# A change to a kernel

A Trainium2 kernel in raw Bass. Each change is traced through the code before it is run; then its result is given, and at the end why.

## The inputs

From the reference program:

~~~python
kernel_name = 'mk_xattn_ffn_d1_seqx_r8_d8fa98'
~~~

The reference program's inputs, by name, type and shape:

~~~text
x: float32 [32, 64, 512]
ctx_4096: float32 [32, 64, 512]
L0_xattn_Wq: float32 [512, 512]
L0_xattn_bq: float32 [512]
L0_xattn_Wk: float32 [512, 512]
L0_xattn_bk: float32 [512]
L0_xattn_Wv: float32 [512, 512]
L0_xattn_bv: float32 [512]
L0_xattn_interference: float32 [16, 4, 4]
L0_xattn_amp: float32 [1]
L0_xattn_Wo: float32 [512, 512]
L0_xattn_bo: float32 [512]
L0_ffn_qweight_gu: uint32 [64, 2752]
L0_ffn_qzeros_gu: uint32 [4, 344]
L0_ffn_scales_gu: float32 [4, 2752]
L0_ffn_g_idx_gu: int32 [512]
L0_ffn_qweight_down: uint32 [172, 512]
L0_ffn_qzeros_down: uint32 [10, 64]
L0_ffn_scales_down: float32 [10, 512]
L0_ffn_g_idx_down: int32 [1376]
~~~

## The kernel

This version passes the check below. Parts that the changes do not touch are left out, as marked.

~~~python
import math
from contextlib import ExitStack
import concourse.bass as bass
from concourse import mybir
P = 128
F32 = mybir.dt.float32
F16 = mybir.dt.float16
BF16 = mybir.dt.bfloat16
I32 = mybir.dt.int32
U32 = mybir.dt.uint32
ALU = mybir.AluOpType
ACT = mybir.ActivationFunctionType
AX_X = mybir.AxisListType.X
ABSMAX = bass.bass_isa.ReduceOp.absmax
BATCH, SEQ, DM = 32, 64, 512
HEADS, SUP, DK = 16, 4, 8
INTER, GROUPS_GU, GROUPS_D = 1376, 4, 10
EPS = 1e-5
KB = DM // P
TOK = 256
TILES = TOK // P
NCHUNK = BATCH * SEQ // TOK
NB = TOK // SEQ
# ... lines 24 to 27 left out
VCOLS = 2 * DK + 1
# ... lines 29 to 31 left out
TOP = 14
# ... lines 33 to 39 left out
PRE, EACH, TAIL = (24, 24), (24, 6, 18, 24), (12, 16, 14, 18)
BUDGET = list(PRE) + list(EACH) * NB + list(TAIL)
SLICES = len(BUDGET)
ENDS = [sum(BUDGET[:k + 1]) for k in range(SLICES)]
assert ENDS[-1] == FFN_UNITS
IN_BATCH = [[len(PRE) + len(EACH) * b + j for j in range(len(EACH))] for b in range(NB)]
AT_TAIL = [len(PRE) + len(EACH) * NB + j for j in range(len(TAIL))]
WORDER = (1, 2, 0, 3)
GU_COLS = [(h * INTER + c0, n) for h in range(2) for c0, n in ((0, 512), (512, 512), (1024, INTER - 1024))]
PIECES = [[(kb, False, c0, n) for c0, n in GU_COLS[3 * h:3 * h + 3]] for kb in range(KB) for h in range(2)]
PIECES += [[(fb, True, 0, DM) for fb in range(f0, min(f0 + 2, FB))] for f0 in range(0, FB, 2)]
# ... lines 51 to 61 stand in the diff
    if isinstance(value, int) and value <= 0:
        return
    engine.wait_ge(semaphore, value)
def build(nc, x, ctx_in, Wq, bq, Wk, bk, Wv, bv, interference, amp, Wo, bo,
          qw_gu, qz_gu, sc_gu, gi_gu, qw_d, qz_d, sc_d, gi_d, out):
    with ExitStack() as stack:
        def sb(name, shape, dt):
            return stack.enter_context(nc.sbuf_tensor(name, shape, dt))
        def sem(name):
            return stack.enter_context(nc.semaphore(name))
        WT = sb("WT", [P, 4, 2, KB, DM], F16)
        WGU = sb("WGU", [P, 2, KB, 2 * INTER], F16)
        WD = sb("WD", [P, 2, FB, DM], F16)
        ident = sb("ident", [P, P], F32)
# ... lines 76 to 82 stand in the diff
        stats = sb("stats", [P, 4, 6], F32)
        mv = sb("mv", [P, 4, 2], F32)
# ... lines 85 to 92 left out
        at = [0]
# ... lines 94 to 101 left out
        cin = carve(4096, F32).rearrange("p (t n) -> p t n", t=TILES)
# ... lines 103 to 124 left out
            def take(nbytes, dt):
                pos[0] += nbytes
                return carve(nbytes, dt, pos[0] - nbytes)
            return take, pos
        take, pos = carver(setup_at)
        wraw_all = take(32768, F32).rearrange("p (w g n) -> p w g n", w=4, g=KB)
        wraw = [wraw_all[:, i] for i in (2, 1, 0, 3)]
        tmat = take(2048, F32).rearrange("p (g n) -> p g n", g=KB)
# ... lines 133 to 141 stand in the diff
        wint = [take(DM * 4, U32) for _ in range(2)]
        wbf = [take(DM * 2, BF16) for _ in range(2)]
        dq = [take(DM * 4, F32) for _ in range(4)]
        hot_gu = take(DM * 2, BF16)
        hot_d = take(INTER * 2, BF16)
        sc3_d = take(DM * 2, BF16)
        z_d = take(DM * 2, BF16)
        WD_f = WD[:, :, :, :].rearrange("p s f n -> p (s f n)").bitcast(F32)
        WGU_f = WGU[:, :, :, :].rearrange("p s f n -> p (s f n)").bitcast(F32)
        def words(base, start, n):
            assert start + n <= base.shape[1]
# ... lines 153 to 167 stand in the diff
        AB, JB, GB, UB = bank[0:4], bank[4:6], bank[6], bank[7]
        MX = maxima[:, 0, 0:11]
# ... lines 170 to 172 left out
        SC = small[:, 42:53]
        IV = small[:, 53:64]
        KQ, KK, KV, KSM, KWO, KTANH, KH, KY = (small[:, 64 + i:65 + i] for i in range(8))
# ... lines 176 to 179 left out
        BQR = small[:, 84:92]
# ... lines 181 to 196 stand in the diff
            "t_hi", "t_lo", "qk_evicted", "qm_ready", "v_evicted", "v_hi", "v_lo",
# ... lines 198 to 203 left out
        x_d, c_d, y_d = tile_rows(x), tile_rows(ctx_in), tile_rows(out)
        def ap(base, part, nparts, off, dims):
            a = base[part:part + nparts]
            return bass.AP(a.tensor, a.offset + off, [list(a.ap[0])] + [list(d) for d in dims])
# ... lines 208 to 218 left out
        def v_dmas(e, c, first):
# ... lines 220 to 223 left out
            for bb in range(2):
                for q in range(2):
                    e.dma_start(ap(vv, 64 * q, 64, (2 * bb + q) * row, [(4 * row, 2), (1, row)]),
# ... lines 227 to 232 stand in the diff
                e.wait_ge(S["xln_ready"], 2 * c + 2)
                e.dma_start(xin, x_d[c + 1]).then_inc(S["x_loaded"], 16)
# ... lines 235 to 243 stand in the diff
                    e.wait_ge(S[f"y_stored{t}"], 16 * c)
# ... lines 245 to 253 left out
        def sync_setup(e):
            e.dma_start(inter_all, interference.rearrange("h i j -> (h i j)").partition_broadcast(P)).then_inc(S["const_loaded"], 16)
            e.dma_start(AMP, amp.partition_broadcast(P)).then_inc(S["const_loaded"], 16)
# ... lines 257 to 280 stand in the diff
            dst = qw_st[i % 2]
            if is_gu(i):
                e.dma_start(dst[:, 0:INTER],
                            bass.AP(qw_gu.tensor, qw_gu.offset + (i // 2) * 16 * 2 * INTER + (i % 2) * INTER,
                                    [[2 * INTER, 16], [0, 8], [1, INTER]])
                            ).then_inc(S[f"qw_loaded{i % 2}"], 16)
                return
            for k, (fb, _, _, _) in enumerate(PIECES[i]):
                m = width(fb)
                e.dma_start(dst[0:m, k * DM:(k + 1) * DM],
                            bass.AP(qw_d.tensor, qw_d.offset + fb * 16 * DM, [[DM, m // 8], [0, 8], [1, DM]])
                            ).then_inc(S[f"qw_loaded{i % 2}"], 16)
# ... lines 293 to 324 stand in the diff
            _, (blk, down, c0, cols) = DQ_UNITS[n]
# ... lines 326 to 344 stand in the diff
            e.wait_ge(ready, count)
            t = int(name[-1])
            for kb in range(KB):
                mm = e.transpose(tb[:, kb * P:(kb + 1) * P], src[:, t, kb * P:(kb + 1) * P], ident[:, :])
            mm.then_inc(S["tr_done"], 1)
# ... lines 350 to 410 left out
        def pe_chunk(e, c, first=False, last=False):
            f = None if first else c - 1
            ffn = iter(()) if first else pe_ffn(e, f)
# ... lines 414 to 421 stand in the diff
                    if cost is None:
# ... lines 423 to 443 stand in the diff
                    pe_transpose_tile(e, c, f"x2T{i}", xln, S["x2ln_ready"], 2 * (c - 1) + i + 1)
# ... lines 445 to 454 left out
            for b in range(NB):
# ... lines 456 to 460 left out
                pe_turn_max(e, c, b)
# ... lines 462 to 470 stand in the diff
            pe_values(e, c, SLOTS // 2 - 2)
# ... lines 472 to 568 left out
        def ffn_slots():
# ... lines 570 to 576 left out
            where = lambda x: min(k for k in range(SLICES) if ENDS[k] > x - 1e-6)
# ... lines 578 to 608 stand in the diff
            _, (blk, down, c0, cols) = DQ_UNITS[n]
            m = width(blk) if down else P
            dst = WD[0:m, 0, blk, :] if down else WGU[:, 0, blk, c0:c0 + cols]
            e.wait_ge(S["d_w"], n + 1)
            e.activation(dst, dq[n % 4][0:m, 0:cols], ACT.Copy).then_inc(S["d_hi"], 1)
        def act_dequant_scaled(e, n):
            if not 0 <= n < ND:
# ... lines 616 to 637 stand in the diff
                reached(e, S["p_lo"], SLOTS * c - 3 + G)
# ... lines 639 to 651 left out
        def act_ffn(e, f, slot):
            for u in range(UNITS):
                blocks = min(2, FB - 2 * u)
                m, cols = width(2 * u), blocks * TOK
                if G_AT[u] == slot:
# ... lines 657 to 659 left out
                    e.activation(hbuf[0:m, u % 2, 0:cols], GB[0:m, 0:cols], ACT.Tanh,
                                 scale=KTANH[0:m]).then_inc(S["tanh_done"], 1)
                if U_AT[u] + 1 == slot:
                    e.wait_ge(S["h_ready"], UNITS * f + u + 1)
                    e.activation(hT[0:m, 0, 2 * u:2 * u + blocks, :].rearrange("p a t -> p (a t)"),
# ... lines 665 to 672 stand in the diff
            e.wait_ge(S["nm_turned"], NB * c + b + 1)
            e.activation(nmT[:, :], AB[0][:, 0:P], ACT.Copy).then_inc(S["nm_ready"], 1)
# ... lines 675 to 684 left out
        def act_v_hi(e, c):
            for t in range(TILES):
                e.wait_ge(S["v_evicted"], 2 * c + t + 1)
                reached(e, S["v_stacked"], 64 * c)
                e.activation(ap(vsb[:, t], 0, P, 0, [(VROW, HEADS), (HEADS * VROW, 2), (1, 16)]),
                             pring[:, 2 + t, :].rearrange("p (h q n) -> p h q n", h=HEADS, q=2), ACT.Copy).then_inc(S["v_hi"], 1)
        def act_chunk(e, c, first=False, last=False):
# ... lines 692 to 707 stand in the diff
            if not first:
# ... lines 709 to 741 left out
        def link(e, ins):
            n_setup[0] += 1
            ins.then_inc(S["dve_setup"], 1)
# ... lines 745 to 750 stand in the diff
            e.tensor_scalar(smalli[:, 1:2], smalli[:, 0:1], 7, 2, ALU.bitwise_and, ALU.logical_shift_left)
# ... lines 752 to 755 left out
            e.tensor_copy(GM, smalli[:, 5:6]).then_inc(S["gm_ready"], 1)
# ... lines 757 to 761 left out
            e.tensor_scalar(sel[:, :, :].rearrange("p i n -> p (i n)"), pring[:, 0, :], KEY, None,
                            ALU.is_equal).then_inc(S["sel_ready"], 1)
            e.memset(nmf[:, :, :], 0.0)
# ... lines 765 to 770 stand in the diff
            link(e, e.tensor_scalar(own, own, T3, None, ALU.is_equal))
            e.wait_ge(S["const_loaded"], 16 * 5)
# ... lines 773 to 784 left out
            ins.then_inc(S["t_ready"], 1)
# ... lines 786 to 817 stand in the diff
# ... lines 818 to 847 left out
            for w, kw in enumerate((KQ, KK)):
                for v in range(2):
                    mk = MASK[:, 2 * w + v:2 * w + v + 1]
                    e.tensor_tensor(KMASK[:, 2 * w + v:2 * w + v + 1], kw, mk, ALU.mult)
# ... lines 852 to 860 stand in the diff
                ins = e.memset(vsb[:, t, :, :, 34:36], 0.0)
            link(e, ins)
        def dve_wlo(e, i):
# ... lines 864 to 878 stand in the diff
            i, (blk, down, c0, cols) = DQ_UNITS[n]
            m = width(blk) if down else P
            if n == units_before(i):
                earlier = sum(piece_loads(k) for k in range(i % 2, i + 1, 2))
                e.wait_ge(S[f"qw_loaded{i % 2}"], 16 * earlier)
            reached(e, S["d_conv"], n - 1)
            at_col = (blk % 2) * DM if down else c0 % INTER
            e.tensor_scalar(wint[n % 2][0:m, 0:cols], qw_st[i % 2][0:m, at_col:at_col + cols],
                            smalli[0:m, 1:2].bitcast(U32), 15,
                            ALU.logical_shift_right, ALU.bitwise_and).then_inc(S["d_int"], 1)
        def dve_dequant_w(e, n):
            if not 0 <= n < ND:
                return
            _, (blk, down, c0, cols) = DQ_UNITS[n]
# ... lines 893 to 899 stand in the diff
# ... lines 900 to 928 left out
        def dve_ffn(e, f, slot):
# ... lines 930 to 940 left out
            for t in range(TILES):
                if D_AT[t] == slot:
# ... lines 943 to 945 left out
# ... lines 946 to 954 stand in the diff
# ... lines 955 to 976 left out
        def dve_chunk(e, c, first=False, last=False):
# ... lines 978 to 980 left out
# ... lines 981 to 986 stand in the diff
            if first:
# ... lines 988 to 995 stand in the diff
# ... lines 996 to 1002 left out
            for b in range(NB):
# ... lines 1004 to 1009 left out
                for name in EXTRAS[b][0]:
# ... lines 1011 to 1019 stand in the diff
# ... lines 1020 to 1045 left out
        def pool_link(e, ins):
            n_pool[0] += 1
            ins.then_inc(S["pool_setup"], 1)
            e.wait_ge(S["pool_setup"], n_pool[0])
        n_pool = [0]
        def pool_setup(e):
# ... lines 1052 to 1058 left out
            e.affine_select(out=ident[:, :], in_=ident[:, :], compare_op=ALU.not_equal, fill=1.0, base=0,
                            pattern=[[-1, P]], channel_multiplier=1).then_inc(S["pool_const"], 1)
            v = maskm.rearrange("p (a m d) -> p a m d", a=4, m=4)
            pat = [[-32, 4], [0, 4], [-4, 8]]
            pool_link(e, e.affine_select(out=v, in_=v, compare_op=ALU.is_ge, fill=0.0, base=0, pattern=pat,
# ... lines 1064 to 1098 stand in the diff
            _, (blk, down, c0, cols) = DQ_UNITS[n]
            m = width(blk) if down else P
            hi, lo = ((WD[0:m, i, blk, :] if down else WGU[:, i, blk, c0:c0 + cols]) for i in range(2))
            e.wait_ge(S["d_hi"], n + 1)
            e.tensor_tensor(lo, dq[n % 4][0:m, 0:cols], hi, ALU.subtract).then_inc(S["d_lo"], 1)
# ... lines 1104 to 1108 left out
        def pool_xres(e, c):
            for t in range(TILES):
                e.tensor_tensor(xres[:, t, :], xin[:, t, :], bo_row[:, :], ALU.add).then_inc(S["xres_ready"], 1)
        def pool_ffn(e, f, slot):
            for u in range(UNITS):
                if U_AT[u] + 1 == slot:
# ... lines 1115 to 1117 left out
                    e.wait_ge(S["h_hi"], UNITS * f + u + 1)
# ... lines 1119 to 1126 stand in the diff
            a = s % 4
# ... lines 1128 to 1133 stand in the diff
                slot = IN_BATCH[b]
# ... lines 1135 to 1225 left out
~~~

## The check

Each version is built for the chip and then run in the instruction-level simulator with its race detector on. The run must end, and the outputs must be finite and agree with the reference within bounds. A version can fail by a data race, a semaphore race, a deadlock, NaN or inf, wrong values, a read of memory that it has not written, or a refusal by the build. The simulator fills memory that was never written with NaN and refuses most reads of bytes that still belong to an earlier tile.

## Change 1, to the kernel above

~~~diff
--- before.py
+++ after.py
@@ -51,11 +51,18 @@
 DQ_UNITS = [(i, unit) for i, piece in enumerate(PIECES) for unit in piece]
 ND = len(DQ_UNITS)
 PARTS = 3
-TICKS = ND + 3
-FIRST_SLOT = 2
-TICK_ENDS = [0] * FIRST_SLOT + [TICKS * (k + 1) // (SLICES - FIRST_SLOT) for k in range(SLICES - FIRST_SLOT)]
-def ticks(slot):
-    return range(TICK_ENDS[slot - 1] if slot else 0, TICK_ENDS[slot])
+TICKS = ND + 5
+PLACES = ["tables", "bias", "fold0", "fold1", "fold2", "fold3", "ctx2", "ctx4", "ctx6", "ctx8", "scales", "w0", "w1",
+          "keys", "values"] + list(range(SLICES))
+TICKS_AT = {"tables": 2, "bias": 2, "fold0": 2, "fold1": 2, "fold2": 2, "fold3": 2, "ctx2": 1, "ctx4": 1, "ctx6": 1,
+            "ctx8": 1, "scales": 2, "w0": 2, "w1": 2, "keys": 2, "values": 2}
+BATCH_TICKS = [slot[j] for slot in IN_BATCH for j in (0, 2, 3)] + AT_TAIL[:2]
+assert sum(TICKS_AT.values()) + len(BATCH_TICKS) == TICKS
+TICKS_AT.update((k, 1) for k in BATCH_TICKS)
+TWO_PAIRS = sum(TICKS_AT[p] for p in PLACES[:PLACES.index("values") + 1]) - 2
+def ticks(place):
+    before = sum(TICKS_AT.get(p, 0) for p in PLACES[:PLACES.index(place)])
+    return range(before, before + TICKS_AT.get(place, 0))
 def width(block):
     return min(P, INTER - P * block)
 def reached(engine, semaphore, value):
@@ -76,7 +83,7 @@
         ident16 = sb("ident16", [P, P], BF16)
         bv_row = sb("bv_row", [P, DM], F32)
         bo_row = sb("bo_row", [P, DM], F32)
-        small = sb("small", [P, 124], F32)
+        small = sb("small", [P, 140], F32)
         maxima = sb("maxima", [P, 2, 12], F32)
         smalli = sb("smalli", [P, 8], I32)
         bqk = sb("bqk", [P, 2, KB], F32)
@@ -133,9 +140,13 @@
         maskm = take(512, F32)
         iv = take(64, F32)
         eye4 = take(16, F32)
+        early = [take(2048, F32) for _ in range(KB)]
+        bvx = take(2048, F32)
+        inter_all, inter_own, own = early[0][:, 0:HEADS * SUP * SUP], early[0][:, 256:512], early[1][:, 0:4 * SUP]
+        zraw_d = early[1][:, 4 * SUP:4 * SUP + DM // 8].bitcast(U32)
+        zint_d, scd = early[2].bitcast(U32), early[3]
+        rest_d = take(2048, F32)
         wop = [take(2048, F32) for _ in range(KB)]
-        bvx = take(2048, F32)
-        inter_all, inter_own, own = wop[0][:, 0:HEADS * SUP * SUP], wop[1][:, 0:HEADS * SUP * SUP], wop[2][:, 0:4 * SUP]
         take, pos = carver(max(pos[0], body0_end))
         PIECE = INTER * 4
         qw_st = [take(PIECE, U32) for _ in range(2)]
@@ -153,15 +164,15 @@
             return base[:, start:start + n]
         sc3_gu = words(WD_f, 0, INTER).bitcast(BF16)
         z_gu = words(WD_f, INTER, INTER).bitcast(BF16)
-        scgu = words(WD_f, 2 * INTER, 2 * INTER)
+        gidx_d, hot_f = words(WD_f, 2 * INTER, INTER), words(WD_f, 3 * INTER, INTER)
         o = [0]
         def temp(n):
             o[0] += n
             return words(WGU_f, o[0] - n, n)
-        rest_gu, rest_d, scd = temp(2 * INTER), temp(DM), temp(DM)
-        zint = temp(2 * INTER).bitcast(U32)
-        zraw_gu, zraw_d = temp(2 * INTER // 8).bitcast(U32), temp(DM // 8).bitcast(U32)
-        gidx_gu, gidx_d, hot_f = temp(DM), temp(INTER), temp(INTER)
+        SCW, ZW = 2 * INTER * GROUPS_GU // P, 2 * INTER // 64
+        scw, restw, sc3w = temp(SCW), temp(SCW), temp(PARTS * SCW // 2 + 1)[:, 0:PARTS * SCW // 2].bitcast(BF16).rearrange("p (i n) -> p i n", i=PARTS)
+        zraww, zintw, zw = temp(ZW).bitcast(U32), temp(8 * ZW).bitcast(U32), temp(4 * ZW).bitcast(BF16)
+        gidx_gu, hot_fg, hot_gg = temp(DM), temp(DM), temp(DM)
         cmax_st = WT[:, :, :, :, :].rearrange("p w s k n -> p (w s k n)").bitcast(F32).rearrange(
             "p (c n) -> p c n", c=NCHUNK)
         bank = [stack.enter_context(nc.psum_tensor(f"bank{i}", [P, 512], F32)) for i in range(8)]
@@ -181,16 +192,18 @@
         MXC = small[:, 92:92 + NCHUNK]
         KMASK = small[:, 104:108]
         BMASK = small[:, 108:124].rearrange("p (w v k) -> p w v k", w=2, v=2)
+        MXQ, MRQ, BDQ, SCQ = (small[:, 124 + 2 * i:126 + 2 * i] for i in range(4))
         GM = small[:, 100:101]
         KEY = small[:, 101:102]
         LIFT = small[:, 102:103]
         S = {n: sem(n) for n in (
             *(f"w_loaded{w}" for w in range(4)), *(f"ctxm_loaded{c}" for c in range(NCHUNK)),
-            "const_loaded", "bo_loaded", "sc_loaded", "gi_loaded", "z_loaded", "qw_loaded0", "qw_loaded1",
+            "const_loaded", "bo_loaded", "sc_loaded", "gi_loaded", "gid_loaded", "z_loaded", "qw_loaded0", "qw_loaded1",
             "pool_const", "pool_iv", "pool_setup", "dve_setup", "gm_ready", "ident16_ready", "vv_zeroed", "sc_zeroed",
             "t_ready", "wmax_done", "wo_permuted", "fold_done", "fold_evicted", "bias_done", "bias_evicted",
             "max_ready", "max_all", "scale_ready", "whi_done", "wlo_done",
-            "sc_high", "sc_rest", "hot_ready", "z_ready",
+            "scw_loaded", "zw_loaded", "wide_ready", "zwide_ready", "sc_table", "z_table", "maxq_ready", "maxq_all", "scq_ready",
+            "sc_high", "sc_rest", "hot_ready", "hotd_ready", "zd_ready",
             "d_int", "d_conv", "d_gathered", "d_scaled", "d_w", "d_hi", "d_lo",
             "x_loaded", "ctx_loaded", "v_stacked", "y_stored0", "y_stored1",
             "tr_done", "proj_done", "s_done", "pv_done", "wo_done", "g_done", "u_done", "d_done",
@@ -227,6 +240,7 @@
                                 ap(vsb, 64 * bb, 64, q * row, [(2 * row, 2), (1, row)])).then_inc(S["v_stacked"], 16)
         def sync_chunk(e, c, first=False):
             if first:
+                load_next_piece(e, 8)
                 load_ctx(e, 1)
             if not is_last(c):
                 e.wait_ge(S["xres_ready"], 2 * c + 2)
@@ -235,9 +249,8 @@
             reached(e, S["pv_done"], SLOTS * c)
             v_dmas(e, c, first)
             if first:
-                for i in range(2, len(PIECES)):
-                    e.wait_ge(S["d_int"], units_before(i - 1))
-                    load_piece(e, i)
+                for i in range(9, len(PIECES)):
+                    load_next_piece(e, i)
             else:
                 store(e, c - 1)
                 for t in range(TILES):
@@ -257,24 +270,47 @@
             for i, b in enumerate((bq, bk)):
                 e.dma_start(BQR[:, 4 * i:4 * i + 4], b.rearrange("(g p) -> p g", p=P), allow_slow_non_contiguous=True).then_inc(S["const_loaded"], 16)
             e.dma_start(bv_row[:, 0:KB], bv.rearrange("(g p) -> p g", p=P), allow_slow_non_contiguous=True).then_inc(S["const_loaded"], 16)
-            e.dma_start(zraw_gu[0:GROUPS_GU, :], qz_gu).then_inc(S["z_loaded"], 16)
+            e.dma_start(scw, sc_gu.rearrange("g (r n) -> (g r) n", r=32)).then_inc(S["scw_loaded"], 16)
+            e.dma_start(zraww[0:32, :], qz_gu.rearrange("g (r n) -> (g r) n", r=8)).then_inc(S["zw_loaded"], 16)
+            e.dma_start(gidx_gu[0:96, :].bitcast(I32), gi_gu.partition_broadcast(96)).then_inc(S["gi_loaded"], 16)
             e.dma_start(zraw_d[0:GROUPS_D, :], qz_d).then_inc(S["z_loaded"], 16)
-            for w in WORDER:
-                e.dma_start(wraw[w], (Wq, Wk, Wv, Wo)[w].rearrange("(g p) n -> p g n", p=P)).then_inc(S[f"w_loaded{w}"], 16)
-                if w == WORDER[0]:
-                    e.dma_start(gidx_gu[0:96, :].bitcast(I32), gi_gu.partition_broadcast(96)).then_inc(S["gi_loaded"], 16)
-                    e.dma_start(gidx_d[0:96, :].bitcast(I32), gi_d.partition_broadcast(96)).then_inc(S["gi_loaded"], 16)
             e.wait_ge(S["sc_zeroed"], 1)
             for i in range(PARTS):
-                e.dma_start(scgu[32 * i:32 * i + GROUPS_GU, :], sc_gu).then_inc(S["sc_loaded"], 16)
                 e.dma_start(scd[32 * i:32 * i + GROUPS_D, :], sc_d).then_inc(S["sc_loaded"], 16)
-            for c in range(NCHUNK):
-                e.dma_start(cmax_st[:, c].rearrange("p (t n) -> p t n", t=TILES), c_d[c]).then_inc(S[f"ctxm_loaded{c}"], 16)
+            load_piece(e, 0)
+            load_w(e, 1)
+            e.dma_start(gidx_d[0:96, :].bitcast(I32), gi_d.partition_broadcast(96)).then_inc(S["gid_loaded"], 16)
+            load_piece(e, 1)
+            e.wait_ge(S["sc_zeroed"], 2)
+            e.wait_ge(S["wide_ready"], 1)
+            for i in range(PARTS):
+                for g in range(GROUPS_GU):
+                    e.dma_start(sc3_gu[32 * i + g:32 * i + g + 1, :], sc3w[32 * g:32 * g + 32, i, :]).then_inc(S["sc_table"], 16)
+            e.wait_ge(S["zwide_ready"], 1)
+            for g in range(GROUPS_GU):
+                e.dma_start(z_gu[g:g + 1, :], zw[8 * g:8 * g + 8, :]).then_inc(S["z_table"], 16)
+            load_w(e, 2), load_w(e, 0)
+            load_next_piece(e, 2)
+            load_w(e, 3)
+            load_ctx_max(e, 0), load_ctx_max(e, 1)
+            load_next_piece(e, 3)
+            load_ctx_max(e, 2), load_ctx_max(e, 3)
+            load_next_piece(e, 4)
+            load_ctx_max(e, 4), load_ctx_max(e, 5)
+            load_next_piece(e, 5)
+            load_ctx_max(e, 6), load_ctx_max(e, 7)
             e.dma_start(cin, c_d[0]).then_inc(S["ctx_loaded"], 16)
             e.dma_start(xin, x_d[0]).then_inc(S["x_loaded"], 16)
-            load_piece(e, 0)
-            load_piece(e, 1)
             e.dma_start(bo_row[:, :], bo.partition_broadcast(P)).then_inc(S["bo_loaded"], 16)
+            load_next_piece(e, 6)
+            load_next_piece(e, 7)
+        def load_w(e, w):
+            e.dma_start(wraw[w], (Wq, Wk, Wv, Wo)[w].rearrange("(g p) n -> p g n", p=P)).then_inc(S[f"w_loaded{w}"], 16)
+        def load_ctx_max(e, c):
+            e.dma_start(cmax_st[:, c].rearrange("p (t n) -> p t n", t=TILES), c_d[c]).then_inc(S[f"ctxm_loaded{c}"], 16)
+        def load_next_piece(e, i):
+            e.wait_ge(S["d_int"], units_before(i - 1))
+            load_piece(e, i)
         is_gu = lambda i: i < 2 * KB
         piece_loads = lambda i: 1 if is_gu(i) else len(PIECES[i])
         def load_piece(e, i):
@@ -293,32 +329,47 @@
         def units_before(i):
             return sum(len(piece) for piece in PIECES[:i])
         def pe_setup(e):
+            pe_ticks(e, "tables")
             e.wait_ge(S["t_ready"], 2)
             e.wait_ge(S["pool_const"], 1)
             for i in range(2):
                 for g in range(KB):
-                    mm = e.matmul(bank[4][:, 4 * i + g:4 * i + g + 1], tmat[:, g, :], BQR[:, 4 * i + g:4 * i + g + 1],
+                    mm = e.matmul(bank[0][:, 4 * i + g:4 * i + g + 1], tmat[:, g, :], BQR[:, 4 * i + g:4 * i + g + 1],
                                   start=True, stop=True)
             for g in range(KB):
-                mm = e.matmul(bank[5][:, g * P:(g + 1) * P], bvx[:, g * P:(g + 1) * P], tmat[:, g, :],
+                mm = e.matmul(bank[1][:, g * P:(g + 1) * P], bvx[:, g * P:(g + 1) * P], tmat[:, g, :],
                               start=True, stop=True)
             mm.then_inc(S["bias_done"], 1)
+            pe_ticks(e, "bias")
             for i, w in enumerate(WORDER):
-                banks = bank[4 * (i % 2):4 * (i % 2) + 4]
                 e.wait_ge(S[f"w_loaded{w}"], 16)
-                reached(e, S["fold_evicted"], i - 1)
-                if i == 1:
+                if i:
+                    e.wait_ge(S["fold_evicted"], i)
+                else:
                     e.wait_ge(S["bias_evicted"], 1)
                 if w == 3:
                     e.wait_ge(S["wo_permuted"], 1)
                 for cb in range(KB):
                     for g in range(KB):
                         if w < 3:
-                            mm = e.matmul(banks[cb][:, g * P:(g + 1) * P], wraw[w][:, g, cb * P:(cb + 1) * P],
+                            mm = e.matmul(AB[cb][:, g * P:(g + 1) * P], wraw[w][:, g, cb * P:(cb + 1) * P],
                                           tmat[:, g, :], start=True, stop=True)
                         else:
-                            mm = e.transpose(banks[cb][:, g * P:(g + 1) * P], wop[g][:, cb * P:(cb + 1) * P], ident[:, :])
+                            mm = e.transpose(AB[cb][:, g * P:(g + 1) * P], wop[g][:, cb * P:(cb + 1) * P], ident[:, :])
                 mm.then_inc(S["fold_done"], 1)
+                pe_ticks(e, f"fold{i}")
+            for place in ("ctx2", "ctx4", "ctx6", "ctx8", "scales"):
+                pe_ticks(e, place)
+            e.wait_ge(S["fold_evicted"], 4)
+            for t in range(TILES):
+                pe_transpose_tile(e, -1, f"cT{t}", cin, S["ctx_loaded"], 16)
+            pe_ticks(e, "w0")
+            pe_ticks(e, "w1")
+        def pe_ticks(e, place):
+            for n in ticks(place):
+                pe_dequant(e, n - 2)
+        def dq_banks(n):
+            return (JB[0], JB[1]) if n < TWO_PAIRS and n % 2 == 0 else (GB, UB)
         def pe_dequant(e, n):
             if not 0 <= n < ND:
                 return
@@ -326,19 +377,24 @@
             m = width(blk) if down else P
             hot, z, sc3, groups = (hot_d, z_d, sc3_d, GROUPS_D) if down else (hot_gu, z_gu, sc3_gu, GROUPS_GU)
             pick = slice(blk * P, blk * P + m)
+            diff, scale = dq_banks(n)
             if n == 0:
-                e.wait_ge(S["hot_ready"], 2)
-                e.wait_ge(S["z_ready"], 2)
-                e.wait_ge(S["sc_high"], 6)
+                e.wait_ge(S["hot_ready"], 1)
+                e.wait_ge(S["sc_table"], 16 * PARTS * GROUPS_GU)
+                e.wait_ge(S["z_table"], 16 * GROUPS_GU)
                 e.wait_ge(S["ident16_ready"], 1)
-            reached(e, S["d_w"], n)
-            e.matmul(UB[0:m, 0:cols], hot[0:64 + groups, pick], sc3[0:64 + groups, c0:c0 + cols], start=True, stop=True)
-            e.matmul(GB[0:m, 0:cols], hot[0:groups, pick], z[0:groups, c0:c0 + cols], start=True, stop=False)
+            if down and blk == 0:
+                e.wait_ge(S["hotd_ready"], 1)
+                e.wait_ge(S["zd_ready"], 1)
+                e.wait_ge(S["sc_high"], 3)
+            reached(e, S["d_w"], n - 1 if n < TWO_PAIRS else n)
+            e.matmul(scale[0:m, 0:cols], hot[0:64 + groups, pick], sc3[0:64 + groups, c0:c0 + cols], start=True, stop=True)
+            e.matmul(diff[0:m, 0:cols], hot[0:groups, pick], z[0:groups, c0:c0 + cols], start=True, stop=False)
             e.wait_ge(S["d_conv"], n + 1)
-            e.matmul(GB[0:m, 0:cols], ident16[0:m, 0:m], wbf[n % 2][0:m, 0:cols], start=False, stop=True).then_inc(S["d_gathered"], 1)
+            e.matmul(diff[0:m, 0:cols], ident16[0:m, 0:m], wbf[n % 2][0:m, 0:cols], start=False, stop=True).then_inc(S["d_gathered"], 1)
         def t_bank(c, name):
             if isinstance(c, int) and c < 0:
-                return {"cT0": AB[2], "cT1": AB[3], "xT0": GB, "xT1": UB}[name]
+                return {"cT0": AB[2], "cT1": AB[3], "xT0": AB[0], "xT1": AB[1]}[name]
             return {"x2T0": GB, "x2T1": UB}.get(name, JB[1])
         def pe_transpose_tile(e, c, name, src, ready, count):
             tb = t_bank(c, name)
@@ -414,8 +470,7 @@
             spent = [0]
             def ffn_slice(k):
                 if first:
-                    for n in ticks(k):
-                        pe_dequant(e, n - 1)
+                    pe_ticks(e, k)
                     return
                 while spent[0] < ENDS[k] - 1e-6:
                     cost = next(ffn, None)
@@ -423,21 +478,22 @@
                         break
                     spent[0] += cost
             if first:
-                e.wait_ge(S["fold_evicted"], 4)
-                for t in range(TILES):
-                    pe_transpose_tile(e, -1, f"cT{t}", cin, S["ctx_loaded"], 16)
                 e.wait_ge(S["wlo_done"], 1)
                 e.wait_ge(S["t_lo"], t_at(-1, "cT1"))
             pe_project(e, 1, 0, AB[0], cxT)
             pe_project(e, 1, 1, AB[1], cxT)
             if first:
+                pe_ticks(e, "keys")
                 e.wait_ge(S["wlo_done"], 2)
                 for t in range(TILES):
                     pe_rows(e, 2, t, AB[2 + t], cxT, S["proj_done"])
+                pe_ticks(e, "values")
+                e.wait_ge(S["qk_evicted"], 2)
                 for i in range(TILES):
                     pe_transpose_tile(e, -1, f"xT{i}", xln, S["xln_ready"], i + 1)
                 e.wait_ge(S["wlo_done"], 3)
                 e.wait_ge(S["t_lo"], t_at(-1, "xT1"))
+                e.wait_ge(S["d_w"], TWO_PAIRS)
             else:
                 e.wait_ge(S["y_ready"], 2 * c)
                 for i in range(TILES):
@@ -462,9 +518,9 @@
                 pe_extras(e, c, EXTRAS[b][0])
                 ffn_slice(slot[1])
                 pe_scores_turned(e, c, b)
-                ffn_slice(slot[2])
                 if b:
                     pe_values(e, c, 2 * b - 1)
+                ffn_slice(slot[2])
                 pe_extras(e, c, EXTRAS[b][1])
                 ffn_slice(slot[3])
             ffn_slice(AT_TAIL[0])
@@ -578,31 +634,55 @@
             return [where(v) for v in g], [where(v) for v in u], [where(v) for v in d]
         G_AT, U_AT, D_AT = ffn_slots()
         def act_setup(e):
+            for i in range(2):
+                act_scale_part(e, i)
+            act_ticks(e, "tables")
             e.wait_ge(S["bias_done"], 1)
-            e.activation(bv_row[:, :], bank[5][:, :], ACT.Copy)
-            e.activation(bqk[:, :, :].rearrange("p a b -> p (a b)"), bank[4][:, 0:8], ACT.Copy).then_inc(S["bias_evicted"], 1)
+            e.activation(bv_row[:, :], bank[1][:, :], ACT.Copy)
+            e.activation(bqk[:, :, :].rearrange("p a b -> p (a b)"), bank[0][:, 0:8], ACT.Copy).then_inc(S["bias_evicted"], 1)
+            act_ticks(e, "bias")
             for i, w in enumerate(WORDER):
+                if w == 3:
+                    act_permute(e)
                 e.wait_ge(S["fold_done"], i + 1)
                 e.wait_ge(S["wmax_done"], i + 1)
                 for cb in range(KB):
-                    ins = e.activation(wraw[w][:, cb], bank[4 * (i % 2) + cb][:, :], ACT.Copy)
+                    ins = e.activation(wraw[w][:, cb], AB[cb][:, :], ACT.Copy)
                 ins.then_inc(S["fold_evicted"], 1)
-                if i == 1:
-                    act_scale_part(e, 0)
+                act_ticks(e, f"fold{i}")
+            for place in ("ctx2", "ctx4", "ctx6", "ctx8"):
+                act_ticks(e, place)
+            act_scale_part(e, 2)
+            act_ticks(e, "scales")
             e.wait_ge(S["scale_ready"], 1)
             act_whi(e, 0)
             act_hi(e, -1, "cT0"), act_hi(e, -1, "cT1")
+            act_ticks(e, "w0")
             act_whi(e, 1)
+            act_ticks(e, "w1")
+        def act_permute(e):
+            e.wait_ge(S["w_loaded3"], 16)
+            for g in range(KB):
+                for hh in range(2):
+                    for j in range(2):
+                        for a in range(2):
+                            at = (4 * hh + 2 * j + a) * 64
+                            ins = e.activation(wop[g][:, at:at + 64].rearrange("p (i q d) -> p i q d", i=KB, q=2),
+                                               ap(wraw[3][:, g], 0, P, 64 * hh + 32 * a + j, [(128, KB), (2, 2), (4, 8)]), ACT.Copy)
+            ins.then_inc(S["wo_permuted"], 1)
+        def act_ticks(e, place):
+            for n in ticks(place):
+                act_dequant_scaled(e, n - 2)
+                act_dequant_hi(e, n - 4)
         def act_whi(e, i):
             w = WORDER[i]
             e.activation(WT[:, w, 0], wraw[w], ACT.Copy, scale=SC[:, w:w + 1]).then_inc(S["whi_done"], 1)
         def act_scale_part(e, i):
             if i == 0:
-                e.wait_ge(S["sc_loaded"], 32 * PARTS)
+                e.wait_ge(S["sc_loaded"], 16 * PARTS)
             else:
-                e.wait_ge(S["sc_rest"], 2 * i)
-            for k, (dst, src) in enumerate(((sc3_gu, scgu if i == 0 else rest_gu), (sc3_d, scd if i == 0 else rest_d))):
-                e.activation(dst[0:96 - 32 * i, :], src[0:96 - 32 * i, :], ACT.Copy).then_inc(S["sc_high"], 1)
+                e.wait_ge(S["sc_rest"], i)
+            e.activation(sc3_d[0:96 - 32 * i, :], (scd if i == 0 else rest_d)[0:96 - 32 * i, :], ACT.Copy).then_inc(S["sc_high"], 1)
         def act_dequant_hi(e, n):
             if not 0 <= n < ND:
                 return
@@ -616,22 +696,12 @@
                 return
             _, (blk, down, c0, cols) = DQ_UNITS[n]
             m = width(blk) if down else P
+            if n == 0:
+                e.wait_ge(S["scq_ready"], 1)
             e.wait_ge(S["d_gathered"], n + 1)
             reached(e, S["d_lo"], n - 3)
-            e.activation(dq[n % 4][0:m, 0:cols], GB[0:m, 0:cols], ACT.Copy,
-                         scale=SC[0:m, 6:7] if down else SC[0:m, 5:6]).then_inc(S["d_scaled"], 1)
-        def act_dequant(e, k):
-            act_dequant_scaled(e, k - 1)
-            act_dequant_hi(e, k - 2)
-            act_dequant_conv(e, k)
-        def act_dequant_conv(e, n):
-            if not 0 <= n < ND:
-                return
-            _, (blk, down, c0, cols) = DQ_UNITS[n]
-            m = width(blk) if down else P
-            e.wait_ge(S["d_int"], n + 1)
-            reached(e, S["d_gathered"], n - 1)
-            e.activation(wbf[n % 2][0:m, 0:cols], wint[n % 2][0:m, 0:cols], ACT.Copy).then_inc(S["d_conv"], 1)
+            e.activation(dq[n % 4][0:m, 0:cols], dq_banks(n)[0][0:m, 0:cols], ACT.Copy,
+                         scale=SCQ[0:m, 1:2] if down else SCQ[0:m, 0:1]).then_inc(S["d_scaled"], 1)
         def act_qk(e, c, i, w, G):
             e.wait_ge(S["proj_done"], 6 * c + i + 1)
             if w == 1:
@@ -665,8 +735,7 @@
                                  hbuf[0:m, u % 2, 0:cols], ACT.Copy).then_inc(S["h_hi"], 1)
         def act_slot(e, c, k, first):
             if first:
-                for n in ticks(k):
-                    act_dequant(e, n)
+                act_ticks(e, k)
             else:
                 act_ffn(e, c - 1, k)
         def act_copy_max(e, c, b):
@@ -692,16 +761,16 @@
             act_qk(e, c, 0, 1, 0)
             if first:
                 act_whi(e, 2)
+                act_ticks(e, "keys")
             else:
                 act_hi(e, c, "x2T0"), act_hi(e, c, "x2T1")
             act_qk(e, c, 1, 1, 1)
             if first:
                 act_whi(e, 3)
-                act_scale_part(e, 1)
                 act_v_hi(e, c)
+                act_ticks(e, "values")
                 e.wait_ge(S["wlo_done"], 3)
                 act_hi(e, -1, "xT0"), act_hi(e, -1, "xT1")
-                act_scale_part(e, 2)
             act_qk(e, c, 4 if first else 2, 0, 0)
             act_qk(e, c, 5 if first else 3, 0, 1)
             act_slot(e, c, 0, first)
@@ -745,6 +814,7 @@
             e.wait_ge(S["dve_setup"], n_setup[0])
         def dve_setup(e):
             e.memset(MX, 0.0)
+            e.memset(MXQ, 0.0)
             link(e, e.memset(NHALF, -0.5))
             e.wait_ge(S["pool_iv"], 1)
             e.tensor_scalar(smalli[:, 5:6], smalli[:, 0:1], 31, None, ALU.bitwise_and)
@@ -765,6 +835,8 @@
             for k in range(2):
                 for v in range(2):
                     e.tensor_scalar(MASK[:, 2 * k + v:2 * k + v + 1], smalli[:, 2 + k:3 + k], float(v), None, ALU.is_equal)
+            dve_tables(e)
+            dve_ticks(e, "tables")
             link(e, e.tensor_copy(T1, smalli[:, 4:5]))
             e.tensor_scalar(eye4, eye4, T1, None, ALU.is_equal)
             link(e, e.tensor_tensor(T3, smalli[:, 6:7], T1, ALU.add))
@@ -786,32 +858,28 @@
             for g in range(KB):
                 ins = e.tensor_copy(bvx[:, g * P:(g + 1) * P], ap(bv_row, 0, P, g, [(0, P)]))
             ins.then_inc(S["t_ready"], 1)
-            e.tensor_copy(ident16[:, :], ident[:, :]).then_inc(S["ident16_ready"], 1)
             e.tensor_reduce(MX[:, 10:11], iv, AX_X, ALU.max, apply_absolute_value=True)
-            for i, w in enumerate(WORDER):
+            dve_ticks(e, "bias")
+            dve_zeros_d(e)
+            for i in range(4):
+                w = WORDER[i]
                 e.wait_ge(S[f"w_loaded{w}"], 16)
-                if i == 3:
-                    for g in range(KB):
-                        for hh in range(2):
-                            for j in range(2):
-                                for a in range(2):
-                                    at = (4 * hh + 2 * j + a) * 64
-                                    ins = e.tensor_copy(wop[g][:, at:at + 64].rearrange("p (i q d) -> p i q d", i=KB, q=2),
-                                                        ap(wraw[3][:, g], 0, P, 64 * hh + 32 * a + j, [(128, KB), (2, 2), (4, 8)]))
-                    ins.then_inc(S["wo_permuted"], 1)
                 e.tensor_reduce(MX[:, w:w + 1], wraw[w], mybir.AxisListType.XY, ALU.max, apply_absolute_value=True).then_inc(S["wmax_done"], 1)
-            e.wait_ge(S["bias_evicted"], 1)
-            e.tensor_reduce(MX[:, 5:6], bqk[:, 0, :], AX_X, ALU.max, apply_absolute_value=True)
-            e.tensor_reduce(MX[:, 6:7], bqk[:, 1, :], AX_X, ALU.max, apply_absolute_value=True)
-            e.tensor_reduce(MX[:, 7:8], bv_row[:, :], AX_X, ALU.max, apply_absolute_value=True)
-            e.wait_ge(S["sc_loaded"], 32 * PARTS)
-            e.tensor_reduce(MX[0:GROUPS_GU, 8:9], scgu[0:GROUPS_GU, :], AX_X, ALU.max, apply_absolute_value=True)
-            e.tensor_reduce(MX[0:GROUPS_D, 9:10], scd[0:GROUPS_D, :], AX_X, ALU.max, apply_absolute_value=True)
+                dve_ticks(e, f"fold{i}")
+                if i == 1:
+                    e.wait_ge(S["bias_evicted"], 1)
+                    e.tensor_reduce(MX[:, 5:6], bqk[:, 0, :], AX_X, ALU.max, apply_absolute_value=True)
+                    e.tensor_reduce(MX[:, 6:7], bqk[:, 1, :], AX_X, ALU.max, apply_absolute_value=True)
+                    e.tensor_reduce(MX[:, 7:8], bv_row[:, :], AX_X, ALU.max, apply_absolute_value=True)
             for c in range(NCHUNK):
                 e.wait_ge(S[f"ctxm_loaded{c}"], 16)
                 ins = e.tensor_reduce(MXC[:, c:c + 1], cmax_st[:, c], AX_X, ALU.max, apply_absolute_value=True)
+                if c % 2 and c < NCHUNK - 1:
+                    dve_ticks(e, f"ctx{c + 1}")
             link(e, ins)
+            e.tensor_copy(MX[:, 8:10], MXQ)
             e.tensor_reduce(MX[:, 4:5], MXC, AX_X, ALU.max).then_inc(S["max_ready"], 1)
+            dve_ticks(e, "ctx8")
             e.wait_ge(S["x_loaded"], 16)
             for t in range(TILES):
                 ln_stats(e, "x", 0, t, xin[:, t, :])
@@ -852,9 +920,12 @@
                     e.tensor_scalar(BMASK[:, w, v, :], bqk[:, w, :], mk, None, ALU.mult)
             link(e, e.memset(LIFT, math.log(P_SCALE)))
             e.tensor_scalar(bv_row[:, :], bv_row[:, :], sc(9), None, ALU.mult).then_inc(S["scale_ready"], 1)
+            dve_ticks(e, "scales")
             dve_wlo(e, 0)
             dve_lo(e, -1, "cT0"), dve_lo(e, -1, "cT1")
+            dve_ticks(e, "w0")
             dve_wlo(e, 1)
+            dve_ticks(e, "w1")
             e.wait_ge(S["fold_done"], 4)
             for t in range(TILES):
                 e.memset(vsb[:, t, :, :, 16:18], 1.0)
@@ -864,15 +935,45 @@
             w = WORDER[i]
             e.wait_ge(S["whi_done"], i + 1)
             e.scalar_tensor_tensor(WT[:, w, 1], wraw[w], SC[:, w:w + 1], WT[:, w, 0], ALU.mult, ALU.subtract).then_inc(S["wlo_done"], 1)
-        def dve_zeros(e):
-            e.wait_ge(S["z_loaded"], 32)
-            for i, (groups, cols, raw, dst) in enumerate(((GROUPS_GU, 2 * INTER, zraw_gu, z_gu), (GROUPS_D, DM, zraw_d, z_d))):
-                reached(e, S["z_ready"], i)
-                for k in range(8):
-                    ins = e.tensor_scalar(ap(zint, 0, groups, k, [(8, cols // 8)]), raw[0:groups, :], 4 * k, 15,
-                                          ALU.logical_shift_right, ALU.bitwise_and)
-                link(e, ins)
-                e.tensor_scalar(dst[0:groups, 0:cols], zint[0:groups, 0:cols], -1.0, -1.0, ALU.mult, ALU.add).then_inc(S["z_ready"], 1)
+        def dve_tables(e):
+            e.wait_ge(S["pool_const"], 1)
+            e.tensor_copy(ident16[:, :], ident[:, :]).then_inc(S["ident16_ready"], 1)
+            e.wait_ge(S["scw_loaded"], 16)
+            e.tensor_reduce(MXQ[:, 0:1], scw, AX_X, ALU.max, apply_absolute_value=True)
+            link(e, e.tensor_copy(sc3w[:, 0, :], scw))
+            link(e, e.tensor_tensor(restw, scw, sc3w[:, 0, :], ALU.subtract))
+            link(e, e.tensor_copy(sc3w[:, 1, :], restw))
+            e.tensor_tensor(sc3w[:, 2, :], restw, sc3w[:, 1, :], ALU.subtract).then_inc(S["wide_ready"], 1)
+            e.wait_ge(S["zw_loaded"], 16)
+            for k in range(8):
+                ins = e.tensor_scalar(ap(zintw, 0, 32, k, [(8, ZW)]), zraww[0:32, :], 4 * k, 15,
+                                      ALU.logical_shift_right, ALU.bitwise_and)
+            link(e, ins)
+            e.tensor_scalar(zw[0:32, :], zintw[0:32, :], -1.0, -1.0, ALU.mult, ALU.add).then_inc(S["zwide_ready"], 1)
+            e.wait_ge(S["sc_loaded"], 16 * PARTS)
+            e.tensor_reduce(MXQ[0:GROUPS_D, 1:2], scd[0:GROUPS_D, :], AX_X, ALU.max, apply_absolute_value=True).then_inc(S["maxq_ready"], 1)
+            e.wait_ge(S["gi_loaded"], 16)
+            h, g, raw = hot_fg[0:96, :], hot_gg[0:96, :], gidx_gu[0:96, :].bitcast(I32)
+            link(e, e.tensor_copy(h, raw))
+            link(e, e.tensor_scalar(g, h, 0.0, float(GROUPS_GU), ALU.is_lt, ALU.mult))
+            link(e, e.tensor_tensor(h, h, g, ALU.add))
+            link(e, e.tensor_scalar(h, h, 0.0, float(GROUPS_GU - 1), ALU.max, ALU.min))
+            e.tensor_scalar(hot_gu[0:96, :], h, GM[0:96], None, ALU.is_equal).then_inc(S["hot_ready"], 1)
+            e.wait_ge(S["maxq_all"], 1)
+            link(e, e.tensor_scalar(BDQ, MRQ, 16.0, 1e-30, ALU.mult, ALU.max))
+            link(e, e.tensor_scalar(BDQ.bitcast(I32), BDQ.bitcast(I32), 0x7F800000, None, ALU.bitwise_and))
+            e.tensor_scalar(SCQ.bitcast(I32), BDQ.bitcast(I32), -1.0, float((254 + TOP) << 23), ALU.mult, ALU.add).then_inc(S["scq_ready"], 1)
+        def dve_ticks(e, place):
+            for n in ticks(place):
+                dve_dequant_int(e, n)
+                dve_dequant_w(e, n - 3)
+        def dve_zeros_d(e):
+            e.wait_ge(S["z_loaded"], 16)
+            for k in range(8):
+                ins = e.tensor_scalar(ap(zint_d, 0, GROUPS_D, k, [(8, DM // 8)]), zraw_d[0:GROUPS_D, :], 4 * k, 15,
+                                      ALU.logical_shift_right, ALU.bitwise_and)
+            link(e, ins)
+            e.tensor_scalar(z_d[0:GROUPS_D, 0:DM], zint_d[0:GROUPS_D, 0:DM], -1.0, -1.0, ALU.mult, ALU.add).then_inc(S["zd_ready"], 1)
         def dve_dequant_int(e, n):
             if not 0 <= n < ND:
                 return
@@ -893,7 +994,7 @@
             m = width(blk) if down else P
             w = dq[n % 4][0:m, 0:cols]
             e.wait_ge(S["d_scaled"], n + 1)
-            e.tensor_tensor(w, w, UB[0:m, 0:cols], ALU.mult).then_inc(S["d_w"], 1)
+            e.tensor_tensor(w, w, dq_banks(n)[1][0:m, 0:cols], ALU.mult).then_inc(S["d_w"], 1)
         def ln_stats(e, which, c, t, src):
             k, step = t + (2 if which == "y" else 0), S[f"ln{which}_step"]
             e.bn_stats(stats[:, k, :], src).then_inc(step, 1)
@@ -946,9 +1047,7 @@
                     e.scalar_tensor_tensor(yout[:, t, :], (GB, UB)[t][:, :], KY, x2[:, t, :], ALU.mult, ALU.add).then_inc(S["y_ready"], 1)
         def dve_slot(e, c, k, first):
             if first:
-                for n in ticks(k):
-                    dve_dequant_int(e, n)
-                    dve_dequant_w(e, n - 1)
+                dve_ticks(e, k)
             else:
                 dve_ffn(e, c - 1, k)
         def dve_max(e, c, s):
@@ -981,6 +1080,7 @@
             dve_mask(e, c, 0, 1, 0)
             if first:
                 dve_wlo(e, 2)
+                dve_ticks(e, "keys")
             else:
                 dve_lo(e, c, "x2T0"), dve_lo(e, c, "x2T1")
             dve_mask(e, c, 1, 1, 1)
@@ -988,8 +1088,8 @@
                 dve_wlo(e, 3)
                 dve_v(e, c, 0, 3), dve_v(e, c, 1, 4)
                 dve_v_lo(e, c)
+                dve_ticks(e, "values")
                 dve_lo(e, -1, "xT0"), dve_lo(e, -1, "xT1")
-                dve_zeros(e)
             dve_mask(e, c, 2, 0, 0)
             if not first:
                 dve_v(e, c, 0, 5)
@@ -1011,9 +1111,9 @@
                     if name in (T_LAST if last else T_ORDER):
                         dve_lo(e, c, name)
                 dve_slot(e, c, slot[1], first)
-                dve_slot(e, c, slot[2], first)
                 if b:
                     dve_o(e, c, 2 * b - 1)
+                dve_slot(e, c, slot[2], first)
                 for name in EXTRAS[b][1]:
                     if name in (T_LAST if last else T_ORDER):
                         dve_lo(e, c, name)
@@ -1064,35 +1164,56 @@
                                          channel_multiplier=1))
             e.affine_select(out=v, in_=v, compare_op=ALU.is_ge, fill=0.0, base=3, pattern=[[32, 4], [0, 4], [4, 8]],
                             channel_multiplier=-1).then_inc(S["pool_const"], 1)
-            e.memset(scd[0:96, :], 0.0)
-            e.memset(scgu[0:96, :], 0.0).then_inc(S["sc_zeroed"], 1)
-            pool_hot(e, GROUPS_D, INTER, gidx_d, hot_d)
-            pool_hot(e, GROUPS_GU, DM, gidx_gu, hot_gu)
+            e.memset(scd[0:96, :], 0.0).then_inc(S["sc_zeroed"], 1)
+            e.memset(words(WD_f, 0, INTER)[0:96, :], 0.0).then_inc(S["sc_zeroed"], 1)
+            e.wait_ge(S["maxq_ready"], 1)
+            e.partition_all_reduce(MRQ, MXQ, P, ABSMAX).then_inc(S["maxq_all"], 1)
+            e.wait_ge(S["sc_high"], 1)
+            e.tensor_tensor(rest_d[0:96, :], scd[0:96, :], sc3_d[0:96, :], ALU.subtract).then_inc(S["sc_rest"], 1)
+            e.wait_ge(S["sc_high"], 2)
+            pool_ticks(e, "tables")
+            pool_ticks(e, "bias")
+            for i in range(4):
+                pool_hot_d(e, i)
+                pool_ticks(e, f"fold{i}")
+                if i == 1:
+                    e.tensor_tensor(rest_d[0:64, :], rest_d[0:64, :], sc3_d[0:64, :], ALU.subtract).then_inc(S["sc_rest"], 1)
+            for place in ("ctx2", "ctx4", "ctx6"):
+                pool_ticks(e, place)
             e.wait_ge(S["max_ready"], 1)
             e.partition_all_reduce(MR, MX, P, ABSMAX).then_inc(S["max_all"], 1)
+            pool_ticks(e, "ctx8")
             pool_ln(e, "x", 0)
-            e.wait_ge(S["sc_high"], 2)
-            e.tensor_tensor(rest_gu[0:96, :], scgu[0:96, :], sc3_gu[0:96, :], ALU.subtract).then_inc(S["sc_rest"], 1)
-            e.tensor_tensor(rest_d[0:96, :], scd[0:96, :], sc3_d[0:96, :], ALU.subtract).then_inc(S["sc_rest"], 1)
+            pool_ticks(e, "scales")
             e.wait_ge(S["fold_done"], 4)
             e.memset(vv_words, 0.0).then_inc(S["vv_zeroed"], 1)
-            e.wait_ge(S["sc_rest"], 2)
-            e.wait_ge(S["sc_high"], 4)
-            e.tensor_tensor(rest_gu[0:64, :], rest_gu[0:64, :], sc3_gu[0:64, :], ALU.subtract).then_inc(S["sc_rest"], 1)
-            e.tensor_tensor(rest_d[0:64, :], rest_d[0:64, :], sc3_d[0:64, :], ALU.subtract).then_inc(S["sc_rest"], 1)
-            e.wait_ge(S["bo_loaded"], 16)
-            e.wait_ge(S["wlo_done"], 3)
-            pool_xres(e, 0)
-        def pool_hot(e, groups, rows, gidx, hot):
-            e.wait_ge(S["gi_loaded"], 32)
-            e.wait_ge(S["gm_ready"], 1)
-            h, g = hot_f[0:96, 0:rows], gidx[0:96, :]
-            pool_link(e, e.tensor_copy(h, g.bitcast(I32)))
-            pool_link(e, e.tensor_scalar(g, h, 0.0, float(groups), ALU.is_lt, ALU.mult))
-            pool_link(e, e.tensor_tensor(h, h, g, ALU.add))
-            pool_link(e, e.tensor_scalar(h, h, 0.0, float(groups - 1), ALU.max, ALU.min))
-            e.tensor_scalar(hot[0:96, :], h, GM[0:96], None, ALU.is_equal).then_inc(S["hot_ready"], 1)
-            e.wait_ge(S["hot_ready"], 1)
+            pool_ticks(e, "w0")
+            pool_ticks(e, "w1")
+        def pool_ticks(e, place):
+            for n in ticks(place):
+                pool_dequant_conv(e, n)
+                pool_dequant_lo(e, n - 5)
+        def pool_hot_d(e, part):
+            h, g = hot_f[0:96, :], gidx_d[0:96, :]
+            if part == 0:
+                e.wait_ge(S["gid_loaded"], 16)
+                e.wait_ge(S["gm_ready"], 1)
+                pool_link(e, e.tensor_copy(h, g.bitcast(I32)))
+                pool_link(e, e.tensor_scalar(g, h, 0.0, float(GROUPS_D), ALU.is_lt, ALU.mult))
+            elif part == 1:
+                pool_link(e, e.tensor_tensor(h, h, g, ALU.add))
+            elif part == 2:
+                pool_link(e, e.tensor_scalar(h, h, 0.0, float(GROUPS_D - 1), ALU.max, ALU.min))
+            else:
+                e.tensor_scalar(hot_d[0:96, :], h, GM[0:96], None, ALU.is_equal).then_inc(S["hotd_ready"], 1)
+        def pool_dequant_conv(e, n):
+            if not 0 <= n < ND:
+                return
+            _, (blk, down, c0, cols) = DQ_UNITS[n]
+            m = width(blk) if down else P
+            e.wait_ge(S["d_int"], n + 1)
+            reached(e, S["d_gathered"], n - 1)
+            e.tensor_copy(wbf[n % 2][0:m, 0:cols], wint[n % 2][0:m, 0:cols]).then_inc(S["d_conv"], 1)
         def pool_dequant_lo(e, n):
             if not 0 <= n < ND:
                 return
@@ -1119,8 +1240,7 @@
                     e.tensor_tensor(flat(1), hbuf[0:m, u % 2, 0:cols], flat(0), ALU.subtract).then_inc(S["h_lo"], 1)
         def pool_slot(e, c, k, first):
             if first:
-                for n in ticks(k):
-                    pool_dequant_lo(e, n - 3)
+                pool_ticks(e, k)
             else:
                 pool_ffn(e, c - 1, k)
         def pool_p_lo(e, c, s):
@@ -1128,6 +1248,12 @@
             e.wait_ge(S["p_hi"], SLOTS * c + s + 1)
             e.tensor_tensor(phl[:, a, 1, :], pring[:, a, :], phl[:, a, 0, :], ALU.subtract).then_inc(S["p_lo"], 1)
         def pool_chunk(e, c, first=False, last=False):
+            if first:
+                pool_ticks(e, "keys")
+                e.wait_ge(S["bo_loaded"], 16)
+                e.wait_ge(S["wlo_done"], 3)
+                pool_xres(e, 0)
+                pool_ticks(e, "values")
             pool_slot(e, c, 0, first)
             pool_slot(e, c, 1, first)
             for b in range(NB):
~~~

### Trace

1. Hunks in order.
- Constants: `TICKS = ND + 5`, `PLACES`, `TICKS_AT`, `TWO_PAIRS`, `ticks(place)`.
- `small` grows to 140 columns, with MXQ, MRQ, BDQ, SCQ at 124..131.
- Setup scratch: `early`, `rest_d`, `bvx` moved, `wop` pushed out; table temps re-cut in WD_f and WGU_f.
- Semaphores: `gid_loaded`, `scw_loaded`, `wide_ready`, `zwide_ready`, `sc_table`, `z_table`, `maxq_*`, `scq_ready`, `hotd_ready`, `zd_ready`.
- Sync: loads reordered, pieces 2 to 8 issued early, table DMAs from SBUF to SBUF.
- PE: bias in banks 0 and 1, folds in AB, dequant in JB or GB/UB, xT in AB[0:2], new wait on `d_w`; `pe_values` before slot[2].
- ACT: `act_permute`, scale parts, `act_ticks`. DVE: `dve_tables`, `dve_ticks`, `dve_zeros_d`. Pool: conv, `pool_hot_d`, `pool_ticks`, xres moved.

2. Counts. Units: 8 gate/up pieces of 3 give 24, and FB = 11 down blocks give ND = 35, so TICKS = 40. Named places sum to 2+2+8+4+2+2+2+2+2 = 26; NB = 4 gives 12 batch ticks plus 2 tail ticks, 14. The assert 26+14 = 40 holds. TWO_PAIRS = 26 − 2 = 24. Values owns ticks 24 and 25; the next, 26, lies at `IN_BATCH[0][0]` = slot 2. Slots 0 and 1 own none.

3. Table sizes. SCW = 2752·4/128 = 86, and the sc3w view has 129 words = 258 bf16 = 3·86. ZW = 43 and zw holds 344 bf16 in 32 rows, so eight rows make one z_gu row of 2752. gidx_d and hot_f end at word 4·1376 = 5504 of WD_f's 5632. In bounds.

4. Is sc3_gu fully written where PE reads rows 0..67? `e.memset(words(WD_f, 0, INTER)[0:96, :], 0.0)` raises `sc_zeroed` to 2, and sync waits for 2 and for `wide_ready` before the 12 row DMAs. PE waits `sc_table` 16·12 = 192 and `z_table` 64. Written and ordered.

5. Can early WGU writes hit live temps? `act_dequant_hi(0)` waits `d_w` 1, which follows d_scaled, d_gathered and PE's unit 0, itself behind sc_table, z_table and hot_ready. The temps are dead by then. Unit 24's write over sc3_gu in WD waits d_w 25, behind every gate/up matmul.

6. sc3_d parts: ACT writes 96, 64 and 32 rows, sc_high 1, 2, 3; Pool takes sc_rest 1 after sc_high 1 and sc_rest 2 after sc_high 2. At 'scales' Pool's `pool_dequant_lo(12)` waits d_hi 13, issued by ACT after part 2, so Pool's following vv memset trails the read of rest_d. Body tensors' exact overlap with the shifted scratch is left out.

7. Permute: ACT writes wop after `w_loaded3`, PE waits `wo_permuted`, and wraw[3] is overwritten only after fold_done 4 and wmax_done 4. No cycle, since `act_permute` precedes the wait for fold_done 4.

8. Tick lags. At tick n: DVE does int(n), w(n−3); Pool conv(n), lo(n−5); PE dequant(n−2); ACT scaled(n−2), hi(n−4). First trip: PE dequant(0) at tick 2 ('bias') needs conv(0) from 'tables'; scaled(0) same tick; w(0) at DVE tick 3. Middle, tick 16: PE dequant(14) needs d_w 13 = w(12), DVE tick 15; DVE w(13) needs scaled(13), ACT tick 15. Pool conv(16) needs int(16) and dequant(14). Every edge goes to the same or an earlier tick. Within setup this is acyclic.

9. Pieces: piece 3 waits d_int 6 (tick 5, fold0) and serves tick 9 (fold2). Piece 5 waits 12 (tick 11) and serves tick 15 (ctx8), with ctx 6 and 7 behind it. Piece 8 waits 21 (tick 20, w1) and serves tick 24. Loads arrive before use.

10. Banks: units 0..23 alternate JB (even) and GB/UB (odd). `reached(e, S["d_w"], n - 1 if n < TWO_PAIRS else n)` lets unit n start when unit n−2 is consumed. xT0/xT1 in AB[0:2] wait `qk_evicted` 2. Sound.

11. The releasing wait: in the first chunk PE, after its xT transposes, does `e.wait_ge(S["d_w"], TWO_PAIRS)`, that is d_w ≥ 24. Who gives increment 24? `dve_dequant_w` increments once per unit, so it is w(23). DVE calls `dve_dequant_w(e, n - 3)`; by tick 25 it has done w(22), d_w = 23. The constant subtracts PE's lag of 2, not DVE's lag of 3. w(23) comes only at tick 26, slot 2.

12. Can DVE reach slot 2 while PE stands there? After 'values' DVE does `dve_lo(e, -1, "xT0"), dve_lo(e, -1, "xT1")`, satisfied because the transposes precede PE's wait; then `dve_mask(e, c, 2, 0, 0)`, the first query half. ACT handles that half in `act_qk(e, c, 4 if first else 2, 0, 0)`, which waits `proj_done` 6c+i+1 = 5. The query projection consumes xT, hence stands after PE's wait for t_lo xT1 and therefore after the d_w wait. PE cannot issue it.

13. Could DVE skip ahead? Its queue runs in order, and slot 2 is inside the batch loop, after the query mask. ACT has done scaled(23) at tick 25, so only DVE's position withholds increment 24. The body of `dve_mask` is left out; that it waits for evicted queries rests on its purpose. Even so no DVE tick lies between 'values' and the mask.

14. Cycle: PE waits for d_w 24; DVE stands at the query mask waiting for ACT's eviction; ACT waits for proj_done 5; PE has not issued it. This does not depend on timing.

15. Remaining: the batch reorder puts `pe_values` before slot[2] and `dve_o` before slot[2] alike, consistent. Pool's move of `pool_xres` behind 'keys' needs wlo_done 3, which DVE gives after its keys ticks and wlo(2); no second cycle.

16. Weighing: one fault, certain on every schedule if the mask needs the projected queries, and met before any output is stored. No earlier race or unwritten read was found. The forecast is a hang in the first chunk at the wait for d_w 24.

Verdict before the run: it deadlocks (chance of passing: 7 in 100).

### Result

The version deadlocked.

~~~text
DeadlockException: Deadlock detected!
simulate(): machine quiescent with 48 timeline(s) still parked — deadlock:
  core 0 I-135: parked on SemWait { wait: SyncWait { sync_type: semaphore, id: 154, ant_name: Some("d_int"), wait_mode: sem_ge_imm, wait_value: Some(28), wait_reg: None }, receive_overhead_ns: 0 }
  core 0 I-4547: parked on SemWait { wait: SyncWait { sync_type: semaphore, id: 167, ant_name: Some("proj_done"), wait_mode: sem_ge_imm, wait_value: Some(5), wait_reg: None }, receive_overhead_ns: 4 }
  core 0 I-550: parked on SemWait { wait: SyncWait { sync_type: semaphore, id: 158, ant_name: Some("d_w"), wait_mode: sem_ge_imm, wait_value: Some(24), wait_reg: None }, receive_overhead_ns: 29 }
  core 0 I-5597: parked on SemWait { wait: SyncWait { sync_type: semaphore, id: 176, ant_name: Some("qk_evicted"), wait_mode: sem_ge_imm, wait_value: Some(3), wait_reg: None }, receive_overhead_ns: 7 }
[cut]
~~~

## Trying a fix

Steps 11 to 14 found this: the wait on d_w for 24 is PE's, proj_done 5 is ACT's, qk_evicted 3 is likely DVE's query mask, and d_int 28 is sync's wait before piece 11. TWO_PAIRS must subtract DVE's lag of 3, giving 23, which still covers unit 22, the last on JB.

~~~diff
--- before.py
+++ after.py
@@ -60,5 +60,5 @@
 assert sum(TICKS_AT.values()) + len(BATCH_TICKS) == TICKS
 TICKS_AT.update((k, 1) for k in BATCH_TICKS)
-TWO_PAIRS = sum(TICKS_AT[p] for p in PLACES[:PLACES.index("values") + 1]) - 2
+TWO_PAIRS = sum(TICKS_AT[p] for p in PLACES[:PLACES.index("values") + 1]) - 3
 def ticks(place):
     before = sum(TICKS_AT.get(p, 0) for p in PLACES[:PLACES.index(place)])
~~~

DVE gives d_w 23 in its 'values' ticks, before the query mask, so PE passes. Unit 23 stays on GB/UB and now waits for w(22), whose inputs come from tick 24, so no cycle arises. Unit 23 is still unread in GB/UB during the query projections, which likely use JB. The left-out order of ticks inside the batches, never yet reached, could hide a second fault. Chance of passing: 69 in 100.

The patched version passed the check.

The pass confirms that a wait for 23 ends the hang; a chip was not tried. It cures the fault, adding a little order: unit 23's first matmul now waits for `d_w` 23, not 22. "must subtract" is too strong: `TWO_PAIRS - 1` at PE's wait alone would also do. "still unread in GB/UB" holds for `UB` only: ACT's scaled(23) has read `GB`. The query mask and the queries' banks were guesses.

## Why change 1 failed

The rule comes from the code: a wait must count only increments that can come without anything its own queue issues after it. Here DVE cannot pass the query mask before PE passes the wait, so the count takes DVE's lag. Before the change no such wait was needed: the dequantization ticks began in slot 2, and in the printed lines PE awaited `d_w` only inside `pe_dequant`. The Trainium skill's page on debugging hangs names unsatisfiable semaphore waits as a cause, so a chip would hang too; not run.

The trace in hindsight. Step 11 decided it, and steps 12 to 14 gave the cycle. One false step: step 15 says `wlo_done` 3 is given "after its keys ticks and wlo(2)"; the code calls `dve_wlo(e, 2)` before `dve_ticks(e, "keys")`, so it comes before those ticks. That did not touch the verdict. Steps 12 and 13 rested on the left-out body of `dve_mask`; the parked `qk_evicted` wait likely settles that doubt. Step 6 left the overlap of the shifted scratch open, and the failing run ended too early to settle it; the patched version passed with that scratch unchanged.

To carry over. When a pipeline's stages are moved into shared ticks with different lags, count a wait placed after a tick with the lag of the engine that gives the increment, here 3 for `d_w`, not with the waiting engine's lag. A larger count is safe only where the giving engine can reach the later tick without anything that the waiting engine issues after the wait.
